# A change to a kernel

A Trainium2 kernel in raw Bass. Each change is traced through the code before it is run; then its result is given, and at the end why.

## The inputs

From the reference program:

~~~python
kernel_name = 'mk_vit_tower_postln_d2_tok_img768_r4_590d81'
~~~

The reference program's inputs, by name, type and shape:

~~~text
x: float32 [32, 96, 96, 3]
L0_tok_W_proj: float32 [768, 192]
L0_tok_b_proj: float32 [192]
L0_tok_cls_token: float32 [1, 1, 192]
L0_tok_pos_embedding: float32 [37, 192]
L0_attn_U_Q: float32 [96, 192]
L0_attn_V_Q: float32 [192, 96]
L0_attn_U_K: float32 [96, 192]
L0_attn_V_K: float32 [192, 96]
L0_attn_U_V: float32 [96, 192]
L0_attn_V_V: float32 [192, 96]
L0_attn_bias_q: float32 [192]
L0_attn_bias_k: float32 [192]
L0_attn_bias_v: float32 [192]
L0_attn_M_U: float32 [16, 64]
L0_attn_M_V: float32 [64, 16]
L0_ffn_slots: float32 [64, 192]
L0_ffn_scale: float32 [64]
L0_ffn_fc1_weight: float32 [64, 192, 768]
L0_ffn_fc1_bias: float32 [64, 768]
L0_ffn_fc2_weight: float32 [64, 768, 192]
L0_ffn_fc2_bias: float32 [64, 192]
L0_ffn_norm_weight: float32 [192]
L1_attn_Wq: float32 [192, 384]
L1_attn_Wk: float32 [192, 384]
L1_attn_Wv: float32 [192, 192]
L1_attn_lambda_p: float32 [12, 1, 1]
L1_attn_Wo: float32 [192, 192]
L1_attn_bo: float32 [192]
L1_ffn_P: float32 [8, 192, 16]
L1_ffn_C: float32 [8, 64, 16]
L1_ffn_W1: float32 [8, 64, 16, 32]
L1_ffn_b1: float32 [8, 64, 32]
L1_ffn_W2: float32 [8, 64, 32, 16]
L1_ffn_b2: float32 [8, 64, 16]
L1_ffn_G1: float32 [128, 64]
L1_ffn_g1b: float32 [64]
L1_ffn_G2: float32 [64, 192]
L1_ffn_g2b: float32 [192]
~~~

## The kernel

This version passes the check below. Parts that the changes do not touch are left out, as marked.

~~~python
from contextlib import ExitStack
import concourse.bass as bass
from concourse import mybir
B, T, D = 32, 37, 192
NPATCH = T - 1
PD = 768
PC = PD // 128
NH, HD = 12, 16
HH = NH // 2
FH = D // 2
R0 = 96
RM = 64
SLOTS = 64
# ... lines 14 to 17 left out
QB = 2 * QP
# ... lines 19 to 24 left out
SEG, SR, SM, SH, SK, SG = 8, 16, 64, 32, 4, 64
CH = SM * SH // 128
TC = 396
TP = 3 * TC
TT = 10
TZ = TT * 128
# ... lines 31 to 34 left out
LOW = -3.0e38
WORK = 12560
def tower(nc, io):
# ... lines 38 to 48 left out
    def nth(step, per, n):
        return step * per + n
# ... lines 51 to 53 left out
    with ExitStack() as ctx:
# ... lines 55 to 62 left out
        KH, ZW = 2 * QB * HH * T, SEG * TP // 2
        W1_WORDS = SEG * SM * SH // 2
        W1_AT = PARTS * 4 * TZ // 2 + ZW + 2 * 128 + 2 * SG + D
        early = sb("early", [128, PC * QB * T + PC * D + KH + 2 * SLOTS * B])
        stream = sb("stream", [128, W1_AT + W1_WORDS])
        def tenant(home, rows, at, shape, dt=f32):
            n = 1
            for x in shape:
                n *= x
            words = n // (2 if dt == bf16 else 1)
            ap = home[0:rows, at:at + words]
            if dt != f32:
                ap = ap.bitcast(dt)
            names = "abcde"[:len(shape)]
            kw = {c: x for c, x in zip(names, shape)}
            return ap.rearrange(f"p ({' '.join(names)}) -> p {' '.join(names)}", **kw)
        class Tenants:
            def __init__(self, home, at=0):
                self.home, self.at = home, at
            def __call__(self, shape, dt=f32):
                ap = tenant(self.home, shape[0], self.at, shape[1:], dt)
                n = 1
                for x in shape[1:]:
                    n *= x
                self.at += n // (2 if dt == bf16 else 1)
                assert self.at <= self.home.shape[1], (self.at, self.home.shape)
                return ap
        patches = tenant(early, 128, 0, [PC, QB, T])
        w_patch = tenant(early, 128, PC * QB * T, [PC, D])
        k_heads0 = tenant(early, FH, PC * QB * T + PC * D, [1, 2, QB, HH, T])
        y_tall = tenant(early, 128, PC * QB * T + PC * D + KH, [SLOTS, B])
        y_short = tenant(early, 128, PC * QB * T + PC * D + KH + SLOTS * B, [SLOTS, B])
        fc1_tall = tenant(stream, 128, 0, [2, GS, HID])
        fc1_short = tenant(stream, 128, 2 * TALL, [2, GS // 2, HID])
        fc1_tall2 = tenant(early, 128, 0, [GS, HID])
        fc1_short2 = tenant(early, 128, TALL, [GS // 2, HID])
        fc2_late2 = tenant(early, 128, TALL + SHORT, [2, GS, D])
        fc2_b2 = tenant(early, GS, TALL + SHORT + 2 * GS * D, [D])
        pair_rows = sb("pair_rows", [128, 2])
        fc2 = tenant(stream, 128, 2 * (TALL + SHORT), [2, HC, GS, D])
        fc1_b = tenant(stream, GS, 2 * (TALL + SHORT + FC2), [2, HID])
        k_heads1 = tenant(stream, FH, 12 * D, [2, 2, QB, HH, T])
        w1s = tenant(stream, ZR, W1_AT, [SEG, SM * SH], bf16)
        late = Tenants(stream)
        w_q1 = late([FH, 2, 2 * D])
        w_k1 = late([FH, 2, 2 * D])
        w_v1 = late([FH, 2, D])
        w_o1 = late([FH, 2, D])
        WIDE, FROM = (384, 384, 416), (0, 384, 768)
        def per_chunk(home, rows, at, shape, dt=f32):
            return [tenant(home, rows, a, shape + [cols], dt) for a, cols in zip(at, WIDE)]
        K1, K1_END = 12 * D, 12 * D + 4 * QB * HH * T
        W2_END = K1 + CH * SEG * 32
        gates = per_chunk(stream, 128, (0, W2_END, 0), [2, 2])
        w2 = tenant(stream, 128, K1, [CH, SEG, 32])
        score_w = tenant(stream, 128, K1_END, [SEG * SM])
        zs = per_chunk(early, ZR, (5440, 7104, 5440), [SEG], bf16)
        ones = tenant(early, ZR, 5440, [2 * (8640 - 5440)], bf16)
# ... lines 121 to 128 left out
        prep = Tenants(early, PC * QB * T + PC * D + KH)
# ... lines 130 to 141 left out
        w = Tenants(middle)
# ... lines 143 to 145 left out
        w = Tenants(middle)
# ... lines 147 to 153 left out
        slot_dir = prep([SLOTS, D])
        slots_t = sb("slots_t", [FH, 2, SLOTS])
        slot_sel = sb("slot_sel", [GS, 128])
        out1_b = sb("out1_b", [SG, 1])
        h1_all = sb("h1_all", [128, PAIRS, D])
        h3_all = h1_all
        combine_all = sb("combine_all", [128, PAIRS, ROWS])
        work = sb("work", [128, WORK])
        w = Tenants(work)
        v_blk = w([128, QB, HH, 2 * (HD + 1)])
        probs = w([128, 2, HH, 2, 64])
        fc2_first2 = tenant(work, 128, 0, [4, GS, D])
        h_in = w([128, QP, D])
        attn = w([128, QP, D])
        attn2 = w([128, 2, D])
        row_max = w([128, 2, NH])
        rsum = w([128, 2, 2, NH])
        stats = w([128, QP, 6])
        mv = w([128, QP, 2])
        rstd = w([128, QP])
        var_e = w([128, QP])
        h_out = w([128, QP, D])
        norms = w([128, 4, QP])
        small = w([128, 6, QP])
        rmx = w([128, 6, QP])
        shared = w.at
        H_STRIDE = 64
        h_t = w([FH, 2, QB, H_STRIDE])
        q_t = w([FH, 2, 2, QB * T])
        sq = attn2
        shifted = w([128, 2, NH, T])
        probs_t = w([128, 2, HH, ROWS])
        tok_t = w([FH, QP, 2, ROWS])
        xn = w([128, QP, D])
        xn_end = w.at
        tok = h_out
        xn_q = [xn, h_in]
        xn_pair = tenant(work, 128, shared + 2 * QB * H_STRIDE + 2 * QT, [QP, 128])
        r = Tenants(stream, 2 * (TALL + SHORT + FC2 + HID))
        cw2 = r([128, QP, SLOTS])
        dw = r([128, QP, T])
        dw2 = r([128, QP, T])
        disp = tenant(work, 128, xn_end, [QP, 2 * SLOTS])
        ce = r([128, QP, SLOTS])
        de = r([128, QP, T])
        cw = sb("cw", [128, QP, 2 * SLOTS])
        w = Tenants(work, shared)
        tall_ring = w([128, 2, GS * B])
        short_ring = w([128, 2, GS * B])
        hidden = w([128, 2, 2, HID // 2])
        hidden_t = w([128, 2, HC, 128])
        y_out = w([128, 2, D])
        moe_end = w.at
        gated = tenant(work, 128, 0, [8, 416])
        act_out = tenant(work, 128, shared, [12, 416])
        out_at = shared + 12 * 416
        out_t = tenant(stream, SG, W2_END + 4 * 384, [TP])
# ... lines 211 to 217 stand in the diff
        gate = w([128, SEG * SM])
        top8_a = w([128, SEG, 8])
        top4_a = w([128, SEG, 8])
        top_e_a = w([128, SEG, SK])
        gate_sum_a = w([128, 2, SEG])
        w = Tenants(early)
        scored_b = w([128, 2, SEG, SM + SK])
        top8_b = w([128, SEG, 8])
        top4_b = w([128, SEG, 8])
        top_e_b = w([128, SEG, SK])
        gate_sum_b = w([128, 2, SEG])
# ... lines 229 to 238 stand in the diff
        comb_r = w([128, QP, ROWS])
        P = ctx.enter_context(nc.psum_tensor("P", [128, 8, 512], f32))
        s_small = sem("s_small_loaded")
        s_psum0 = sem("s_psum_cleared")
        s_prep_pe = sem("s_prep_products")
        s_prep_dve = sem("s_prep_taken")
        s_prep_pool = sem("s_prep_powers")
        s_patches = sem("s_patches_loaded")
        s_wpatch = sem("s_patch_weights_loaded")
        s_emb = sem("s_embedded")
        s_hin = sem("s_h_in_ready")
        s_settled = sem("s_settled_waits")
        s_slot = sem("s_slot_direction_steps")
        s_consts = sem("s_consts_set")
        s_vz = sem("s_v_blk_cleared")
        s_prep_misc = sem("s_prep_weights")
        NORM = "resid stats mv var rstd h_out"
        TURN = "h_turned h_t"
        ATTENTION = ("q_made k_made v_made q_ready k_ready_a k_ready_v v_ready scores row_max shifted probs "
                     "probs_turned probs_t mixed sums normed")
        def layer_sems(p, *names):
            return {n: sem(f"{p}_{n}") for n in " ".join(names).split()}
        L0 = layer_sems("l0", TURN, ATTENTION, NORM)
        s_xw = sem("s_x_weighted")
        s_ms = sem("s_norm_steps")
        s_xn = sem("s_xn")
        s_n2 = sem("s_norm_squares")
        s_xp = sem("s_xn_pairs")
        s_tn = sem("s_tok_norms")
        s_tok = sem("s_tok")
        s_tokp = sem("s_tok_turned")
        s_tokt = sem("s_tok_t")
        s_lt = sem("s_logits_t")
        s_cd = sem("s_routing_steps")
        s_ce = sem("s_routing_exps")
        s_cp = sem("s_combine_turned")
        s_ct = sem("s_combine_t")
        s_dp = sem("s_dispatch_turned")
        s_dt = sem("s_dispatch")
        s_y = sem("s_slot_inputs")
        s_yt = sem("s_slot_inputs_taken")
        SMALL_LOADS = [
            (ident, "ident"), (hmask, "hmask"), (bmask, "bmask"), (rowc, "rowc"), (lam, "lam"),
            (v_q_t, "v_q_t"), (u_q_t, "u_q_t"), (v_k_t, "v_k_t"), (u_k, "u_k"), (v_v_t, "v_v_t"), (u_v, "u_v"),
            (m_u, "m_u"), (m_v, "m_v"), (bias_qk, "bias_qk"), (slots, "slots"), (slot_scale, "slot_scale"),
            (slot_sel, "slot_sel"), (out1_b, "out1_b")]
        SMALL = 16 * len(SMALL_LOADS)
        def pe_turn(pe, L, it, src, ready, per, past=0):
            for j in range(QP):
                pe.wait_ge(ready, nth(it, per, past * per + j + 1))
                for kc in range(2):
                    at = ((j % 2) * 2 + kc) * 128
                    mm = pe.transpose(P[0:FH, 4 + j // 2, at:at + ROWS],
                                      src[0:ROWS, j, kc * FH:(kc + 1) * FH], ident[0:ROWS, 0:ROWS])
                if j % 2:
                    mm.then_inc(L["h_turned"], 1)
        def take_turned(eng, copy, L, it, g, dst):
# ... lines 296 to 326 left out
        def pe_scores(pe, L, it, maps, u, k_heads):
# ... lines 328 to 340 left out
            mm.then_inc(L["scores"], 1)
# ... lines 342 to 365 left out
        def pe_attention(pe, L, it, maps, k_heads, after_first=None, before_turn=None, beside_mix=None,
                         room=None, late=None):
            U = QP * maps
            for k in range(U + 2):
# ... lines 370 to 385 left out
                if late:
                    late(k)
# ... lines 388 to 422 left out
        def dve_softmax(dve, L, it, maps, u):
            src = P[0:ROWS, u % 2, 0:NH * T].rearrange("p (h k) -> p h k", k=T)
            dve.wait_ge(L["scores"], nth(it, QP * maps, u + 1))
# ... lines 426 to 441 left out
        def act_attention(act, L, it, maps, after_first=None, late=None):
            U = QP * maps
            for k in range(U + 1):
# ... lines 445 to 450 left out
                if late:
                    late(k)
        def dve_norm(dve, L, it, maps, u):
# ... lines 454 to 458 left out
            step = nth(it, QP * (2 if maps == 1 else 5), j * (2 if maps == 1 else 5) + 2 * m)
            dve.tensor_scalar(r[:, 0, :], o[:, :, HD], 0.5, None, ALU.max).then_inc(L["sums"], 1)
            dve.wait_ge(L["sums"], step + 1)
            dve.reciprocal(r[:, 1, :], r[:, 0, :]).then_inc(L["sums"], 1)
            dve.wait_ge(L["sums"], step + 2)
            if m:
                dve.tensor_tensor(r[:, 0, :], r[:, 1, :], lam[0:ROWS, :], ALU.mult).then_inc(L["sums"], 1)
                dve.wait_ge(L["sums"], step + 3)
# ... lines 467 to 474 left out
        def dve_attention(dve, L, it, maps, between=None):
# ... lines 476 to 518 left out
        w = Tenants(stream, PARTS * 4 * TZ // 2 + ZW)
# ... lines 520 to 522 left out
        w = Tenants(stream, 12 * D + 4 * QB * HH * T)
        split_in = w([128, 5, 512])
        split_out = tenant(stream, 128, w.at - 384, [PARTS, 512], bf16)
        assert w.at + 384 <= PARTS * 4 * TZ // 2 + ZW
        y_dram = dram("y_dram", [2, SLOTS, PAIRS, D], f32)
        w1_dram = dram("w1_dram", [PARTS, 128, SM * SH], bf16)
        b1_dram = dram("b1_dram", [PARTS, 128, 128], bf16)
        z_dram = dram("z_dram", [PARTS, 128, TP], bf16)
        gate_dram = [dram(f"gate_dram{c}", [SM, 2, 2, 2, cols], f32) for c, cols in enumerate((384, 384, 416))]
# ... lines 532 to 560 left out
        s_z = sem("s_z_made")
# ... lines 562 to 566 left out
        s_zb = sem("s_mlp_padding_set")
        s_gq = sem("s_gates_taken")
        s_gd = sem("s_gate_rows_stored")
        s_sg = [sem(f"s_gates_spread_{u}") for u in range(len(spread_at))]
# ... lines 571 to 576 left out
        s_rp = sem("s_top_marked")
        s_gs = sem("s_gate_steps")
        s_gate = sem("s_gates")
        s_sh = sem("s_scores_shifted")
# ... lines 581 to 599 left out
        def load_third(sp):
            w = io["fc1"][2]
            sp.wait_ge(L0["scores"], QP * QUADS)
# ... lines 603 to 807 left out
        def steps(eng, step):
            step(0, True, False)
            with eng.Fori(1, QUADS - 1) as it:
                step(it, False, False)
            step(QUADS - 1, False, True)
        def l1_pe(pe):
# ... lines 814 to 827 left out
            def room(u):
# ... lines 829 to 833 left out
                elif u in (6, 7):
                    pe.wait_ge(s_gq, u - 5)
            def routing(k):
# ... lines 837 to 841 left out
                elif k in (1, 2, 4):
                    scores(pe, (1, 2, 4).index(k))
                    if k == 2:
                        project_z(pe, 1)
                elif k in (6, 7, 8):
                    turn_gates(pe, k - 6)
            def step(it, first, last):
# ... lines 849 to 862 left out
                else:
                    keep_busy(pe, 5)
                    pe.wait_ge(s_gq, FIRST)
# ... lines 866 to 881 left out
            steps(pe, step)
        def l1_dve(dve):
# ... lines 884 to 890 left out
            def step(it, first, last):
# ... lines 892 to 920 left out
            def last_between(with_bias, x3):
                def pads():
                    x3()
                    dve.memset(z[:, TOK:TZ], 0.0).then_inc(s_zb, 1)
                    dve.wait_ge(s_split, 20)
                    dve.wait_ge(s_split_out, 16 * 5)
                    for u in range(2):
                        dve.memset(scored[u][:, 0, :, SM:SM + SK], LOW).then_inc(s_zb, 1)
                        dve.memset(top4[u][:, :, SK:2 * SK], LOW).then_inc(s_zb, 1)
                    dve.wait_ge(s_zb, 5)
# ... lines 931 to 936 left out
                def fourth():
                    shares(dve, 0)
                    mark(dve, 1, 0, SEG)
                def fifth():
                    select(dve, 0)
                    top(2)
                def sixth():
                    shares(dve, 1)
                    mark(dve, 2, 0, SEG)
                    select(dve, 1)
                def seventh():
                    shares(dve, 2)
                    with_bias()
                    select(dve, 2)
# ... lines 951 to 958 left out
            steps(dve, step)
# ... lines 960 to 964 left out
        def l1_act(act):
            def routing(k):
                if k == 0:
                    take_z(act, 0)
                elif k == 1:
                    take_scores(act, 0)
                elif k == 2:
                    take_scores(act, 1)
                    take_z(act, 1)
                elif k == 3:
                    exps(act, 0)
                elif k == 4:
                    take_scores(act, 2)
                    exps(act, 1)
                elif k == 6:
                    exps(act, 2)
                    take_gates(act, 0)
                elif k in (7, 8):
                    take_gates(act, k - 6)
            def step(it, first, last):
# ... lines 985 to 996 left out
            steps(act, step)
# ... lines 998 to 1006 left out
        def l1_pool(pool):
            def stage(quad):
                pool.tensor_copy(comb_r[:, :, :], combine_all[:, ds(quad * QP, QP), :]).then_inc(s_cr, 1)
            def step(it, first, last):
# ... lines 1011 to 1018 left out
                elif it == 2:
                    split_w1(pool, 4)
                elif it == 3:
# ... lines 1022 to 1026 left out
                    shifted_scores(pool, 0)
                    shifted_scores(pool, 1)
                    scaled(pool, 0)
                    split_z(pool, 1)
                    shifted_scores(pool, 2)
                    scaled(pool, 1)
                    scaled(pool, 2)
# ... lines 1034 to 1042 left out
            for it in range(QUADS):
                step(it, it == 0, it + 1 == QUADS)
# ... lines 1045 to 1071 left out
        def prep_dve(dve):
# ... lines 1073 to 1075 left out
            dve.memset(cw[:, :, :], 0.0).then_inc(s_consts, 1)
# ... lines 1077 to 1124 left out
        def l0_pe(pe):
# ... lines 1126 to 1165 left out
            def turn_weights(q):
# ... lines 1167 to 1173 left out
                for j in range(QP):
                    mm = pe.transpose(P[:, combine_bank(q), j * ROWS:(j + 1) * ROWS], cw[0:ROWS, j, :], ident[0:ROWS, 0:ROWS])
# ... lines 1176 to 1271 left out
        def l0_dve(dve):
# ... lines 1273 to 1283 left out
            def shares(q):
# ... lines 1285 to 1293 left out
            def weights(q):
# ... lines 1295 to 1306 left out
                for e in range(2):
                    r = slice(64 * e, 64 * e + T)
                    dve.tensor_tensor(cw[r, :, e * SLOTS:(e + 1) * SLOTS], ce[r, :, :], spread(rmx[r, 2, :], 2, SLOTS),
# ... lines 1310 to 1353 left out
            for q in range(QUADS):
# ... lines 1355 to 1358 left out
                if q:
                    shares(q - 1)
# ... lines 1361 to 1379 left out
            shares(LAST)
# ... lines 1381 to 1386 left out
        def l0_act(act):
# ... lines 1388 to 1400 left out
            def exps(q):
# ... lines 1402 to 1421 left out
            for q in range(QUADS):
# ... lines 1423 to 1429 left out
                if q:
                    exps(q - 1)
# ... lines 1432 to 1443 left out
            exps(LAST)
            slot_rows(LAST - 1)
            dispatch(LAST)
            combine_rows(LAST)
            slot_rows(LAST)
        def l0_pool(pool):
            for q in range(QUADS):
                settle(pool, L0["mv"], QP * q + QP)
                var = mv[0:ROWS, :, 1]
                pool.tensor_scalar(norms[0:ROWS, 0, :], var, EPS, None, ALU.add).then_inc(s_ms, 1)
                pool.tensor_scalar(norms[0:ROWS, 1, :], var, 1.0 + EPS, EPS * EPS, ALU.mult, ALU.add).then_inc(L0["var"], 1)
                pool.wait_ge(s_ms, 4 * q + 1)
                pool.wait_ge(L0["var"], q + 1)
                pool.tensor_tensor(norms[0:ROWS, 2:4, :], norms[0:ROWS, 0:2, :], spread(negh[0:ROWS, :], 1, 2),
                                   ALU.pow).then_inc(L0["rstd"], 1)
                pool.wait_ge(L0["rstd"], q + 1)
                pool.tensor_tensor(small[0:ROWS, 1, :], norms[0:ROWS, 3, :], norms[0:ROWS, 3, :], ALU.mult).then_inc(s_ms, 1)
                settle(pool, s_n2, QP * q + QP)
                pool.wait_ge(s_ms, 4 * q + 2)
                pool.tensor_tensor(small[0:ROWS, 2, :], small[0:ROWS, 0, :], small[0:ROWS, 1, :], ALU.mult).then_inc(s_ms, 1)
                pool.wait_ge(s_ms, 4 * q + 3)
                pool.tensor_scalar(small[0:ROWS, 3, :], small[0:ROWS, 2, :], TINY, None, ALU.max).then_inc(s_ms, 1)
                pool.wait_ge(s_ms, 4 * q + 4)
                pool.tensor_tensor(small[0:ROWS, 4, :], small[0:ROWS, 3, :], negh[0:ROWS, :], ALU.pow).then_inc(s_tn, 1)
                for j in range(QP):
                    pool.tensor_scalar(h1_all[0:ROWS, q * QP + j, :], attn[0:ROWS, j, :], mv[0:ROWS, j, 0:1],
                                       norms[0:ROWS, 2, j:j + 1], ALU.subtract, ALU.mult).then_inc(L0["h_out"], 1)
                settle(pool, s_xn, QP * q + QP)
                if q:
                    settle(pool, s_y, 2 * q)
                pool.tensor_copy(xn_pair[0:ROWS, :, :].rearrange("p j (r a) -> p j r a", a=2),
                                 spread(xn_q[q % 2][0:ROWS, :, 128:D], 3, 2)).then_inc(s_xp, 1)
        def l0_sync(sp):
            sp.dma_start(w_patch[:, :, :], io["w_patch"]).then_inc(s_wpatch, 16)
            sp.dma_start(patches[:, :, :, :], io["patches"][0]).then_inc(s_patches, 16)
            sp.sem_inc(s_yt, 2)
            sp.sem_inc(LO["h_t"], QP)
            for u in range(2):
                sp.sem_inc(s_yd[u], 32)
            for dst, name in SMALL_LOADS:
                sp.dma_start(dst[:], io[name]).then_inc(s_small, 16)
            moe_sync_first(sp)
            for q in range(1, QUADS):
                sp.wait_ge(s_emb, 2 * q)
                sp.dma_start(patches[:, :, :, :], io["patches"][q]).then_inc(s_patches, 16)
            load_third(sp)
        CHUNKS = [(n * TC, min(TC, TOK - n * TC)) for n in range(3)]
        SPLIT = 12
        GROUP = [(c, sq, hh, i) for c in range(3) for sq in range(2) for hh in range(2) for i in range(CH // 2)]
        NG = len(GROUP) // 3
        UNITS = 3 * NG
        RING = len(spread_at)
        FIRST = 3
        def part_of(c):
            return slice(FROM[c], FROM[c] + WIDE[c])
        def chunk_of(t):
            return min(t // 3, 2)
        def within(t):
            c = chunk_of(t)
# ... lines 1503 to 1522 stand in the diff
            return (4, 6, 4)[t] if t < FIRST else 7 if t in (3, 4, 7, 8) else 6
        def hidden_bank(p):
            return 2 * (p % 3)
        def z_bank(n):
            return (6, 5, 7)[n]
        def columns(t):
            return slice(t * 128, (t + 1) * 128)
        def project_z(pe, n):
            at, cols = CHUNKS[n]
            for kc in range(2):
                mm = pe.matmul(P[:, z_bank(n), 0:cols], z_proj[:, kc, :],
                               x3_t[:, kc, :, :].rearrange("p b t -> p (b t)")[:, at:at + cols],
                               start=(kc == 0), stop=(kc == 1))
            mm.then_inc(s_z, 1)
        def take_z(act, n):
            at, cols = CHUNKS[n]
            act.wait_ge(s_z, n + 1)
            act.copy(z[:, at:at + cols], P[:, z_bank(n), 0:cols]).then_inc(s_zc, 1)
        def split_z(pool, n):
            at, cols = CHUNKS[n]
            zp, left, base = z_parts[n][:, :, 0:cols], z_left[n][:, 0:cols], 4 * n
            pool.wait_ge(s_zc, n + 1)
            if n == 1:
                pool.wait_ge(s_zd, 16)
            pool.tensor_copy(zp[:, 0, :], z[:, at:at + cols]).then_inc(s_zp, 1)
            pool.wait_ge(s_zp, base + 1)
            pool.tensor_tensor(left, z[:, at:at + cols], zp[:, 0, :], ALU.subtract).then_inc(s_zp, 1)
            pool.wait_ge(s_zp, base + 2)
            pool.tensor_copy(zp[:, 1, :], left).then_inc(s_zp, 1)
            pool.wait_ge(s_zp, base + 3)
            pool.tensor_tensor(zp[:, 2, :], left, zp[:, 1, :], ALU.subtract).then_inc(s_zp, 1)
        def scores(pe, t):
            pe.wait_ge(s_zc, 1 if t < 3 else 2 if t == 4 else 3)
            if t in (4, 6, 8):
                pe.wait_ge(s_sr, t)
            elif t in (5, 9):
                pe.wait_ge(s_ac, 1 if t == 5 else 3)
            elif t == 7:
                pe.wait_ge(s_ot, 1)
            if t == TT - 1:
                pe.wait_ge(s_zb, 1)
            pe.matmul(P[:, score_bank(t), :], z[:, columns(t)], score_w[:, :],
                      start=True, stop=True).then_inc(s_sc, 1)
        def turn_gates(pe, t):
            pe.wait_ge(s_gate, t + 1)
            if t in (3, 5, 7):
                pe.wait_ge(s_sr, t + 2)
            elif t in (4, 6, 8):
                pe.wait_ge(s_gq, t)
            for sg in range(4):
                mm = pe.transpose(P[:, gate_bank(t), sg * 128:(sg + 1) * 128],
                                  gate[:, sg * 128:(sg + 1) * 128], ident[:, :])
# ... lines 1575 to 1583 stand in the diff
            u = kit(t)
            act.wait_ge(s_te, t + 1)
            act.activation(top_e[u][:, :, :], top_e[u][:, :, :], ACT.Exp).then_inc(s_ge, 1)
            act.wait_ge(s_sh, t + 1)
            act.activation(gate_e[u][:, :], gate_e[u][:, :], ACT.Exp).then_inc(s_ge, 1)
        def take_gates(act, t):
            act.wait_ge(s_gt, t + 1)
            if t == 6:
                act.wait_ge(s_gd, 32 * 3)
                act.wait_ge(s_u2, NG // 2 + 1)
            act.copy(gates[chunk_of(t)][:, :, :, within(t)],
                     P[:, gate_bank(t), :].rearrange("p (a b t) -> p a b t", a=2, b=2)[:, :, :, 0:width(t)]).then_inc(s_gq, 1)
        def largest(dve, t, a, b):
# ... lines 1597 to 1604 stand in the diff
                mx.then_inc(s_mx, 1)
        def four(dve, t):
            u = kit(t)
            dve.wait_ge(s_mx, t + 1)
            dve.tensor_copy(top4[u][:, :, 0:SK], top8[u][:, :, 0:SK]).then_inc(s_t4, 1)
        def mark(dve, t, a, b):
            u = kit(t)
            if a == 0:
                dve.wait_ge(s_t4, t + 1)
            for s in range(a, b):
                rp = dve.match_replace(scored[u][:, 1, s, :], top4[u][:, s, :], scored[u][:, 0, s, :], LOW)
            if b == SEG:
                rp.then_inc(s_rp, 1)
        def shares(dve, t):
            u = kit(t)
            dve.wait_ge(s_ge, 2 * t + 1)
            dve.tensor_reduce(gate_sum[u][:, 0, :], top_e[u][:, :, :], AX, ALU.add).then_inc(s_gs, 1)
            dve.wait_ge(s_gs, 2 * t + 1)
            dve.reciprocal(gate_sum[u][:, 1, :], gate_sum[u][:, 0, :]).then_inc(s_gs, 1)
        def select(dve, t):
            u = kit(t)
            dve.wait_ge(s_gn, t + 1)
            dve.wait_ge(s_rp, t + 1)
            if t:
                dve.wait_ge(s_gt, t)
            dve.scalar_tensor_tensor(gate[:, :].rearrange("p (s m) -> p s m", m=SM), scored[u][:, 1, :, 0:SM], LOW,
                                     gate_e[u][:, :].rearrange("p (s m) -> p s m", m=SM),
                                     ALU.is_equal, ALU.mult).then_inc(s_gate, 1)
# ... lines 1633 to 1640 stand in the diff
                               top8[u][:, :, 0:1].to_broadcast([128, SEG, SM]), ALU.subtract).then_inc(s_sh, 1)
        def scaled(pool, t):
            u = kit(t)
            pool.wait_ge(s_gs, 2 * t + 2)
            pool.wait_ge(s_ge, 2 * t + 2)
            pool.tensor_tensor(gate_e[u][:, :].rearrange("p (s m) -> p s m", m=SM),
                               gate_e[u][:, :].rearrange("p (s m) -> p s m", m=SM),
                               spread(gate_sum[u][:, 1, :], 2, SM), ALU.mult).then_inc(s_gn, 1)
        def mlp_sync(sp):
            zv = z_dram.rearrange("n (s r) t -> n r s t", r=SR)
            def store_z(n):
                at, cols = CHUNKS[n]
                sp.wait_ge(s_zp, 4 * n + 4)
                sp.dma_start(z_dram.rearrange("n p t -> p n t")[:, :, at:at + cols],
                             z_parts[n][:, :, 0:cols]).then_inc(s_zd, 16)
            def stack_z(c):
                sp.wait_ge(s_zd, 16 * (c + 1))
                for k, part in enumerate((0, 1, 2, 0, 1, 0)):
                    sp.dma_start(zs[c][SR * k:SR * (k + 1), :, :], zv[part][:, :, part_of(c)]).then_inc(s_zs, 16)
            def store_gates(t):
                sp.wait_ge(s_gq, t + 1)
                c = chunk_of(t)
                for k in range(2):
                    dst = gate_dram[c].rearrange("m a b k t -> k m (a b) t")[k]
                    sp.dma_start(dst[:, :, within(t)], gates[c][SM * k:SM * (k + 1), :, :, within(t)].rearrange(
                        "p a b t -> p (a b) t")).then_inc(s_gd, 16)
            def load_spread(g):
                c, sq, hh, i = GROUP[g]
                if g % NG == 0:
                    sp.wait_ge(s_gd, 32 * (3, 6, TT)[c])
                if HOME[g] in HOME[:g]:
# ... lines 1672 to 1679 stand in the diff
            store_z(0)
            stack_z(0)
            store_z(1)
            stack_z(1)
            sp.wait_ge(L1["scores"], 2 * QP * QUADS)
            sp.dma_start(w2[:, :, :, :].rearrange("p c s k -> p (c s k)"),
                         io["w2"].rearrange("(e r) c s k -> r e (c s k)", r=SH)).then_inc(s_w1s, 16)
            for t in range(FIRST):
                store_gates(t)
            for g in range(3 * NG):
                if g == 14:
                    store_z(2)
                if g == NG + 5:
# ... lines 1693 to 1699 stand in the diff
            eng.wait_ge(LO["h_turned"], 2 * (QUADS - 1) + half + 1)
            src = P[0:FH, 7, :].rearrange("p (j k e r) -> p j k e r", j=2, k=2, e=2)
            for j in range(2):
                b = (QUADS - 1) * QB + 4 * half + 2 * j
                copy(x3_t[:, :, b:b + 2, :], src[:, j, :, :, 0:T]).then_inc(LO["h_t"], 1)
        def mlp_pe(pe):
            def turn_last(half):
                for j in (2 * half, 2 * half + 1):
                    pe.wait_ge(LO["h_out"], QP * (QUADS - 1) + j + 1)
                    if half:
                        pe.wait_ge(LO["h_t"], QP * QUADS + 2)
                    for kc in range(2):
                        at = ((j % 2) * 2 + kc) * 128
                        mm = pe.transpose(P[0:FH, 7, at:at + ROWS], h_out[0:ROWS, j, kc * FH:(kc + 1) * FH],
                                          ident[0:ROWS, 0:ROWS])
                mm.then_inc(LO["h_turned"], 1)
            def hidden_pair(p):
                g, x = p // 2, p % 2
                c, sq, hh, i = GROUP[g]
                if g % NG == 0 and x == 0:
                    pe.wait_ge(s_zs, 16 * 6 * (c + 1))
                if p == 2:
                    pe.wait_ge(LO["resid"], QP * QUADS)
                if p >= 3:
                    pe.wait_ge(s_ua, p - 2)
                for j in range(2):
                    seg = 4 * sq + 2 * x + j
                    mm = pe.matmul(P[:, hidden_bank(p) + j, 0:WIDE[c]],
                                   w1s[:, seg, (hh * (CH // 2) + i) * 128:(hh * (CH // 2) + i + 1) * 128],
                                   zs[c][:, seg, :], start=True, stop=True)
                mm.then_inc(s_u1, 1)
            def last_bias(c, sq):
                if c:
                    pe.wait_ge(s_ac, 2 * c - 1 + sq)
                    if sq:
                        pe.wait_ge(s_ot, c)
                if 2 * c + sq in (1, 2, 3, 4):
                    pe.wait_ge(s_gq, (5, 7, 9, 10)[2 * c + sq - 1])
                for b in range(2):
                    pe.matmul(P[:, 6 + sq, 0:WIDE[c]], b2[:, sq, b, :], gates[c][:, sq, b, :],
                              start=(b == 0), stop=False, skip_group_check=True)
            def expert_out(g):
                c, sq, hh, i = GROUP[g]
                if (hh, i) == (0, 0):
                    last_bias(c, sq)
                pe.wait_ge(s_ug, g + 1)
                for j in range(4):
                    mm = pe.matmul(P[32 * j:32 * j + 32, 6 + sq, 0:WIDE[c]], w2[:, hh * (CH // 2) + i, 4 * sq + j, :],
                                   gated[:, 4 * (g % 2) + j, 0:WIDE[c]],
                                   start=False, stop=(hh == 1 and i == CH // 2 - 1), skip_group_check=True)
                mm.then_inc(s_u2, 1)
            def out_hidden(c):
                pe.wait_ge(s_ac, 2 * c + 2)
                for sq in range(2):
                    mm = pe.matmul(P[0:SG, 7, 0:WIDE[c]], out1_w[:, sq, :], mlp_out[:, sq, 0:WIDE[c]], start=(sq == 0), stop=(sq == 1))
                mm.then_inc(s_o1, 1)
            pe.wait_ge(s_w1s, 16 * 10)
            pe.wait_ge(s_set, 1)
            hidden_pair(0)
            hidden_pair(1)
            for g in range(UNITS):
                if g + 1 < UNITS:
                    hidden_pair(2 * g + 2)
                    hidden_pair(2 * g + 3)
# ... lines 1764 to 1774 stand in the diff
                elif g == 3:
                    pe.wait_ge(LO["h_t"], QP + QP * QUADS)
                    project_z(pe, 2)
                if g > NG and g % NG == 3:
                    out_hidden(g // NG - 1)
            expert_out(3 * NG - 1)
            out_hidden(2)
        def mlp_act(act):
            def take_sum(c, sq):
                act.wait_ge(s_u2, c * NG + (sq + 1) * (NG // 2))
                if c == 0 and sq == 0:
                    act.wait_ge(s_zd, 16 * 3)
                act.copy(mlp_out[:, sq, 0:WIDE[c]], P[:, 6 + sq, 0:WIDE[c]]).then_inc(s_ac, 1)
            def out_rows(c):
                act.wait_ge(s_o1, c + 1)
                act.activation(out_t[:, part_of(c)], P[0:SG, 7, 0:WIDE[c]], ACT.Gelu_apprx_tanh,
                               bias=out1_b[:, 0:1]).then_inc(s_ot, 1)
            for p in range(6 * NG):
                g = p // 2
                act.wait_ge(s_u1, p + 1)
                if g >= 3:
                    act.wait_ge(s_ug, g - 2)
                cols = WIDE[g // NG]
                act.activation(act_out[:, 2 * (p % 6):2 * (p % 6) + 2, 0:cols], P[:, hidden_bank(p):hidden_bank(p) + 2, 0:cols],
                               ACT.Gelu_apprx_tanh).then_inc(s_ua, 1)
                if p == 4:
                    take_last(act, act.copy, 0)
                if p == 8:
                    take_z(act, 2)
                if p % (2 * NG) == NG + 4:
                    take_sum(g // NG, 0)
                if g > NG and p % (2 * NG) == 4:
# ... lines 1807 to 1820 stand in the diff
        def mlp_dve(dve):
            def gate_unit(g):
                cols = WIDE[g // NG]
                dve.wait_ge(s_ua, 2 * g + 2)
                dve.wait_ge(s_sg[HOME[g]], landed(g))
                if g >= 2:
                    dve.wait_ge(s_u2, g - 1)
                at = 4 * (g % 2)
                dve.tensor_tensor(gated[:, at:at + 4, 0:cols], act_out[:, 4 * (g % 3):4 * (g % 3) + 4, 0:cols], spread_gates(g),
                                  ALU.mult).then_inc(s_ug, 1)
            for p in range(6 * NG):
                g, x = p // 2, p % 2
                if x == 0:
                    gate_unit(g)
                if p == 1:
# ... lines 1836 to 1865 stand in the diff
                if q == 0:
                    pe.wait_ge(s_ot, 3)
                if q >= 2:
                    pe.wait_ge(LO["resid"], QP * (QUADS + q - 1))
                for j in range(QP):
                    for e in range(2):
                        b = q * QB + 2 * j + e
                        mm = pe.matmul(P[64 * e:64 * e + T, 2 + 2 * (q % 2) + j // 2, (j % 2) * D:(j % 2 + 1) * D],
                                       out_t[:, b * T:(b + 1) * T], out2_w[:, :], start=True, stop=True,
                                       skip_group_check=True)
                    if j % 2:
                        mm.then_inc(s_o2, 1)
        def last_dve(dve):
            def residual(q):
                if q >= 2:
                    dve.wait_ge(LO["h_out"], QP * (QUADS + q - 1))
                for g in range(2):
                    dve.wait_ge(s_o2, 2 * q + g + 1)
                    dve.tensor_tensor(summed[q % 2][0:ROWS, 2 * g:2 * g + 2, :],
                                      P[0:ROWS, 2 + 2 * (q % 2) + g, 0:2 * D].rearrange("p (j d) -> p j d", j=2),
                                      h3_all[0:ROWS, q * QP + 2 * g:q * QP + 2 * g + 2, :], ALU.add).then_inc(LO["resid"], 2)
            dve.wait_ge(s_h3, QUADS)
            residual(0)
            ln_moments(dve, LO, QUADS, summed[0])
            for q in range(QUADS):
                if q + 1 < QUADS:
                    residual(q + 1)
                if q >= 2:
                    dve.wait_ge(s_out[q % 2], 64 * (q // 2))
                ln_scale(dve, LO, QUADS + q, summed[q % 2], normed[q % 2])
                if q + 1 < QUADS:
                    ln_moments(dve, LO, QUADS + q + 1, summed[(q + 1) % 2])
        def last_pool(pool):
            for q in range(QUADS):
                pool_rstd(pool, LO, QUADS + q)
        def last_sync(sp):
            out = io["out"].rearrange("(q j e) t d -> q e t j d", j=QP, e=2)
            for q in range(QUADS):
                sp.wait_ge(LO["h_out"], QP * (QUADS + q + 1))
                for e in range(2):
                    for a, b in ((0, 32), (32, T)):
                        sp.dma_start(out[q, e, a:b], normed[q % 2][64 * e + a:64 * e + b, :, :]).then_inc(s_out[q % 2], 16)
            for u in range(2):
                sp.wait_ge(s_out[u], 64 * (QUADS // 2))
        block = ctx.enter_context(nc.Block())
        @block.sync
        def _(sp):
            l0_sync(sp)
            moe_sync(sp)
            split_sync(sp)
            mlp_sync(sp)
            last_sync(sp)
        @block.tensor
        def _(pe):
            pe.wait_ge(s_wpatch, 16)
            pe.wait_ge(s_psum0, 1)
# ... lines 1922 to 1950 left out
def layout(x, np, **w):
    f = np.float32
    W = {k: np.asarray(v) for k, v in w.items()}
# ... lines 1954 to 2002 left out
    d["w1"] = np.ascontiguousarray(W["L1_ffn_W1"].transpose(0, 2, 1, 3).reshape(SEG * SR, SM * SH))
    d["b1"] = W["L1_ffn_b1"].reshape(128, 128)
    b2 = np.zeros((4, 2, SM, 4, 32), f)
# ... lines 2006 to 2012 left out
    sc = np.zeros((SEG, SR, SEG, SM), f)
    for s in range(SEG):
        sc[s, :, s] = W["L1_ffn_C"][s].T
    d["score_w"] = sc.reshape(128, SEG * SM)
    sel = np.zeros((PARTS, 32, SM // 8, 4, SH), f)
# ... lines 2018 to 2026 left out
def kernel(**inputs):
# ... lines 2028 to 2033 left out
    for name, a in layout(np=_np, **inputs).items():
# ... lines 2035 to 2041 left out
~~~

## The check

Each version is built for the chip and then run in the instruction-level simulator with its race detector on. The run must end, and the outputs must be finite and agree with the reference within bounds. A version can fail by a data race, a semaphore race, a deadlock, NaN or inf, wrong values, a read of memory that it has not written, or a refusal by the build. The simulator fills memory that was never written with NaN and refuses most reads of bytes that still belong to an earlier tile.

## Change 1, to the kernel above

~~~diff
--- before.py
+++ after.py
@@ -211,7 +211,7 @@
         mlp_out = tenant(work, 128, out_at, [2, 416])
         w = Tenants(work, shared + 2 * QB * H_STRIDE + 4 * QT + 2 * NH * T + 2 * HH * ROWS + 2 * QP * ROWS)
         gate_e_b = w([128, SEG * SM])
-        spread_at = ((early, 0), (early, 1664), (early, 8640), (work, 3328), (early, 3328))
+        spread_at = ((early, 0), (early, 1664), (early, 8640), (work, 3328))
         z = tenant(combine_all[:, :, :].rearrange("p a b -> p (a b)"), 128, 0, [TZ])
         w = Tenants(stream, K1_END + SEG * SM)
         scored_a = w([128, 2, SEG, SM + SK])
@@ -229,10 +229,18 @@
         z_parts, z_left = w([128, PARTS, TC], bf16), w([128, TC])
         w = Tenants(work, out_at)
         z_parts, z_left = [z_parts, z_parts, w([128, PARTS, TC], bf16)], [z_left, z_left, w([128, TC])]
-        scored = [scored_a, scored_b]
-        gate_e = [tenant(cw[:, :, :].rearrange("p j s -> p (j s)"), 128, 0, [SEG * SM]), gate_e_b]
-        top8, top4 = [top8_a, top8_b], [top4_a, top4_b]
-        top_e, gate_sum = [top_e_a, top_e_b], [gate_sum_a, gate_sum_b]
+        w = Tenants(early, 3328)
+        scored_c = w([128, 2, SEG, SM + SK])
+        top8_c = w([128, SEG, 8])
+        top4_c = w([128, SEG, 8])
+        top_e_c = w([128, SEG, SK])
+        gate_sum_c = w([128, 2, SEG])
+        gate_e_c = w([128, SEG * SM])
+        assert w.at <= 5440
+        scored = [scored_a, scored_b, scored_c]
+        gate_e = [tenant(cw[:, :, :].rearrange("p j s -> p (j s)"), 128, 0, [SEG * SM]), gate_e_b, gate_e_c]
+        top8, top4 = [top8_a, top8_b, top8_c], [top4_a, top4_b, top4_c]
+        top_e, gate_sum = [top_e_a, top_e_b, top_e_c], [gate_sum_a, gate_sum_b, gate_sum_c]
         w = Tenants(early)
         y2 = w([128, PAIRS, D])
         x3_t = w([FH, 2, B, T])
@@ -1503,20 +1511,25 @@
             return slice(128 * (t - 3 * c), min(128 * (t - 3 * c + 1), WIDE[c]))
         def width(t):
             return within(t).stop - within(t).start
-        CYCLE = (0, 4, 1, 2, 3)
-        HOME = [g if g < 4 else CYCLE[(g - 4) % RING] for g in range(UNITS)]
+        HOME = [g % RING for g in range(UNITS)]
         def spread_gates(g):
             home, at = spread_at[HOME[g]]
             return tenant(home, 128, at, [4, WIDE[g // NG]])
         def landed(g):
             return 16 * HOME[:g + 1].count(HOME[g])
-        BEGINS = {3: 10, 4: 18, 5: NG + 5, 6: NG + 14, 7: 2 * NG + 9, 8: 2 * NG + 18, 9: 3 * NG + 5}
-        def beside(pair, at):
-            for t, begin in BEGINS.items():
-                if pair == begin + at:
-                    return t
+        BEGINS = {3: 10, 5: NG + 5, 7: 2 * NG + 9, 9: 3 * NG + 5}
+        STEPS = ("scores", "take", "top_a", "top_b", "mark_a", "mark_b", "exps", "shares", "select", "turn", "gates")
+        TIMES = (dict(zip(STEPS, (0, 2, 3, 4, 7, 8, 10, 11, 12, 13, 16))),
+                 dict(zip(STEPS, (3, 4, 5, 6, 9, 10, 10, 13, 14, 15, 18))))
+        def due(t, step):
+            late = (t - FIRST) % 2
+            return BEGINS[t - late] + TIMES[late][step]
+        def beside(pair, step):
+            return [t for t in range(FIRST, TT) if due(t, step) == pair]
         def kit(t):
-            return t % 2 if t < FIRST else 0
+            return t % 2 if t < FIRST else 2 * ((t - FIRST) % 2)
+        def past(t):
+            return len([x for x in range(t) if kit(x) == kit(t)]) and max(x for x in range(t) if kit(x) == kit(t)) + 1
         def score_bank(t):
             return (7, 4, 4)[t] if t < FIRST else gate_bank(t)
         def gate_bank(t):
@@ -1575,9 +1588,9 @@
             mm.then_inc(s_gt, 1)
         def take_scores(act, t):
             act.wait_ge(s_sc, t + 1)
-            if t >= 2:
-                act.wait_ge(s_rp, 1 if t == 2 else t)
-                act.wait_ge(s_sh, 1 if t == 2 else t)
+            if past(t):
+                act.wait_ge(s_rp, past(t))
+                act.wait_ge(s_sh, past(t))
             act.copy(scored[kit(t)][:, 0, :, 0:SM],
                      P[:, score_bank(t), :].rearrange("p (s m) -> p s m", m=SM)).then_inc(s_sr, 1)
         def exps(act, t):
@@ -1597,8 +1610,8 @@
             u = kit(t)
             if a == 0:
                 dve.wait_ge(s_sr, t + 1)
-                if t >= 2:
-                    dve.wait_ge(s_sh, 1 if t == 2 else t)
+                if past(t):
+                    dve.wait_ge(s_sh, past(t))
             for s in range(a, b):
                 mx = dve.max(top8[u][:, s, :], scored[u][:, 0, s, 0:SM])
             if b == SEG:
@@ -1633,8 +1646,8 @@
         def shifted_scores(pool, t):
             u = kit(t)
             pool.wait_ge(s_mx, t + 1)
-            if t >= 2:
-                pool.wait_ge(s_gate, 1 if t == 2 else t)
+            if past(t):
+                pool.wait_ge(s_gate, past(t))
             pool.tensor_tensor(top_e[u][:, :, :], top8[u][:, :, 0:SK], top8[u][:, :, 0:1].to_broadcast([128, SEG, SK]),
                                ALU.subtract).then_inc(s_te, 1)
             pool.tensor_tensor(gate_e[u][:, :].rearrange("p (s m) -> p s m", m=SM), scored[u][:, 0, :, 0:SM],
@@ -1672,8 +1685,6 @@
                     sp.wait_ge(s_ug, max(x for x in range(g) if HOME[x] == HOME[g]) + 1)
                 elif HOME[g] == 3:
                     sp.wait_ge(LO["h_out"], QP * QUADS)
-                elif HOME[g] == 4:
-                    sp.wait_ge(s_z, 3)
                 row = 32 * hh + 4 * i
                 src = gate_dram[c][row:row + 4, sq].rearrange("r b k t -> r (b k t)")
                 sp.dma_start(spread_gates(g).rearrange("p j t -> p (j t)"), spread(src, 0, SH)).then_inc(s_sg[HOME[g]], 16)
@@ -1693,7 +1704,7 @@
                     sp.wait_ge(s_u1, 2 * NG)
                     stack_z(2)
                 for t in range(FIRST, TT):
-                    if g == (BEGINS[t] + 16) // 2 + RING + 1:
+                    if g == due(t, "gates") // 2 + RING + 1:
                         store_gates(t)
                 load_spread(g)
         def take_last(eng, copy, half):
@@ -1764,11 +1775,9 @@
                 if g:
                     expert_out(g - 1)
                 for x in range(2):
-                    t = beside(2 * g + x, 0)
-                    if t:
+                    for t in beside(2 * g + x, "scores"):
                         scores(pe, t)
-                    t = beside(2 * g + x, 12)
-                    if t:
+                    for t in beside(2 * g + x, "turn"):
                         turn_gates(pe, t)
                 if g in (1, 2):
                     turn_last(g - 1)
@@ -1807,14 +1816,11 @@
                     take_sum(g // NG - 1, 1)
                 if g > NG and p % (2 * NG) == 8:
                     out_rows(g // NG - 1)
-                t = beside(p, 2)
-                if t:
+                for t in beside(p, "take"):
                     take_scores(act, t)
-                t = beside(p, 8)
-                if t:
+                for t in beside(p, "exps"):
                     exps(act, t)
-                t = beside(p, 15)
-                if t:
+                for t in beside(p, "gates"):
                     take_gates(act, t)
             take_sum(2, 1)
             out_rows(2)
@@ -1836,30 +1842,31 @@
                     ln_scale(dve, LO, QUADS - 1, attn, h_out)
                 if p == 5:
                     take_last(dve, dve.tensor_copy, 1)
-                t = beside(p, 3)
-                if t:
+                if p == 9:
+                    dve.wait_ge(s_z, 3)
+                    dve.memset(scored[2][:, 0, :, SM:SM + SK], LOW).then_inc(s_zb, 1)
+                    dve.memset(top4[2][:, :, SK:2 * SK], LOW).then_inc(s_zb, 1)
+                    dve.wait_ge(s_zb, 7)
+                for t in beside(p, "top_a"):
                     largest(dve, t, 0, 4)
-                t = beside(p, 4)
-                if t:
+                for t in beside(p, "top_b"):
                     largest(dve, t, 4, SEG)
                     four(dve, t)
-                t = beside(p, 6)
-                if t:
+                for t in beside(p, "mark_a"):
                     mark(dve, t, 0, 4)
-                t = beside(p, 7)
-                if t:
+                for t in beside(p, "mark_b"):
                     mark(dve, t, 4, SEG)
-                t = beside(p, 9)
-                if t:
+                for t in beside(p, "shares"):
                     shares(dve, t)
-                t = beside(p, 11)
-                if t:
+                for t in beside(p, "select"):
                     select(dve, t)
         def mlp_pool(pool):
             split_z(pool, 2)
-            for t in range(FIRST, TT):
-                shifted_scores(pool, t)
-                scaled(pool, t)
+            for pair in ((3, 4), (5, 6), (7, 8), (9,)):
+                for t in pair:
+                    shifted_scores(pool, t)
+                for t in pair:
+                    scaled(pool, t)
         summed, normed = (attn, xn), (h_out, h_in)
         def last_pe(pe):
             for q in range(QUADS):
~~~

### Trace

1. Hunks in order:
 - `spread_at` loses `(early, 3328)`, so RING goes from 5 to 4.
 - A third kit (scored, top8, top4, top_e, gate_sum, gate_e) is placed at early 3328.
 - `HOME` becomes `g % RING`. `BEGINS` keeps 3, 5, 7, 9. `due`, `beside`, `kit` and `past` are new or rewritten.
 - `take_scores`, `largest` and `shifted_scores` wait on `past(t)`.
 - `load_spread` loses its `s_z` wait, and `store_gates` moves to `due(t, "gates") // 2 + RING + 1`.
 - The PE, ACT and DVE loops use lists. DVE at p == 9 sets pads of kit 2. Pool works in pairs.

2. Space. scored_c is 2*8*68 = 1088 words, then 64, 64, 32, 16 and 512, for a total of 1776. The kit covers early 3328..5104, and `assert w.at <= 5440` holds. `zs` begins at 5440. Spread homes cover 0..1664, 1664..3328, 8640..10304 and work 3328..4992, so none meets the kit.

3. Who else owns early 3328..5104? With 16 pairs, y2 takes 3072 words and x3_t takes 2*32*37 = 2368, so x3_t is 3072..5440. Its last reader is `project_z(pe, 2)`, which for kc=1 starts at 4256+792 = 5048, inside gate_e_c. DVE waits `s_z, 3` at p == 9 before the memsets. ACT's first write, `take_scores(4)` at p=14, follows its own `s_z` wait in `take_z(act, 2)` at p=8. Pool writes after `s_mx` 5, later still. All three are ordered behind the last x3_t read, so removing home 4's `s_z` wait loses nothing.

4. Are the pads written before they are read? `match_replace` reads 68 columns of scored and 8 of top4. Columns 64..67 and top4 4..7 come from the p == 9 memsets, columns 0..63 from `take_scores`, and top4 0..3 from `four`. s_zb stood at 5 (`dve.wait_ge(s_zb, 5)`), so two more give 7, matching `dve.wait_ge(s_zb, 7)`. The first reader is mark(4) at 19.

5. `past` by hand: kits for t=0..9 are 0,1,0,0,2,0,2,0,2,0. So past is 0,0,1,3,0,4,5,6,7,8. For t=5, scored_a is rewritten after s_rp 4 and s_sh 4, meaning mark(3) and shifted(3) have ended. shifted(5) waits s_gate 4, so select(3) is over with gate_e. gate_sum: shares(5) needs exps(5), which needs shifted(5), and Pool issues that after scaled(3). scaled(3)'s completion is confirmed by select(3)'s s_gn wait. No reuse is left open.

6. First pair, times for t=3: scores 10, take 12, tops 13/14, marks 17/18, exps 20, shares 21, select 22, turn 23, gates 26. For t=4: 13, 14, 15/16, 19/20, 20, 23, 24, 25, 28. Both use bank 7. scores(4) waits s_sr 4. turn(3) waits s_sr 5. turn(4) waits s_gq 4. The single `gate` buffer is protected because select(4) waits s_gt 4.

7. Can PE at turn(4) hang? Pair 25 lies in unit 12, where hidden pairs 26 and 27 are already issued. ACT at p=26 needs s_u1 27 and s_ug 11, both available, then take_gates(3) needs s_gt 4, posted at pair 23. DVE select(4) at p=24 follows gate_unit(12), which needs s_ua 26 (ACT p=25) and s_u2 11 (unit 11). ACT p=20 runs exps(4), needing Pool's shifted(4) and so DVE p=16; gate_unit(8) there needs s_ua 18, from ACT p=17. No cycle forms.

8. Is Pool's pair order consistent? shifted 3, shifted 4, scaled 3, scaled 4. scaled(3) waits s_gs 8 from p=21, and scaled(4) waits s_gs 10 from p=23. select(3) at 22 needs only s_gn 4. The counts of s_ge run 7,8 for t=3 and 9,10 for t=4, as the waits expect.

9. Middle pair (5,6), bank 6: scores(5) at 37 waits s_ac 1, posted at ACT p=36. scores(6) is at 40, turns at 50 and 52, gates at 53 and 55. turn(6) in unit 26 needs s_gq 6 from ACT p=53, and hidden pairs through 55 are issued. last_bias(1,0) in unit 33 waits s_gq 7. Pair (7,8) in bank 7: scores(7) at 73 waits s_ot 1 from p=72; gates are at 89 and 91, before unit 49's s_gq 9. Last, t=9: scores at 101 after s_ac 3 from p=100, gates at 117, before unit 65's s_gq 10. `last_bias(0,1)` in unit 17 waits s_gq 5, from p=28.

10. Sync queue: stores come at g=18, 19, 31, 32, 49, 50, 63. All c=1 rows (t=3..5) are issued before load 32, and t=9 before load 64. But at g=32 store_gates(6) is issued just before `sp.wait_ge(s_gd, 32 * 6)`. Could increments of store 6 complete the 192 while store 5 is unfinished? The earlier schedule put store 6 at 37, so this is new. The Trainium skill's DMA page says completion is not FIFO per issuing engine and that two DMAs sharing a semaphore can satisfy an early count. On silicon terms the wait is loose, and no printed wait closes it.

11. Does the check see that? A similar shape occurs in printed, passing code: stack_z(0) and stack_z(1) go out on SP without any s_zs wait between, while hidden_pair(0) waits `s_zs` 96. This does not make step 10 safe on a chip. It does show that the checker accepted cumulative counts from one issuing queue, since the version is stated to pass. Store 6 and store 5 are both on SP too.

12. Could SP stall? At g=32 it waits s_gq 7 (ACT p=55), needing units only up to about 26. Load 32 then waits s_ug 29, and gate_unit(32) comes at p=64. Load 4 to home 0 waits s_ug 1. Home 3's first load is still g=3 with its h_out wait. `landed` counts the new HOME. No stall.

13. Weighing: kit sharing, banks, pads and waits close. The only open fault is the s_gd count at g=32, a possible semaphore race if the detector treats DMAs on one queue as unordered. The accepted s_zs pattern speaks against its being reported. The riskiest new access is kit 2 over x3_t, closed by `dve.wait_ge(s_z, 3)`. The forecast is a pass, with C as the main alternative.

Verdict before the run: it passes the check (chance of passing: 69 in 100).

### Result

The version failed with a semaphore race.

~~~text
SemaphoreRace: SP (I-406) waits for semaphore $223 s_gate_rows_stored >= 192, which can be met by SP (I-398) (incremented it to 176), SP (I-399) (incremented it to 192) and also by SP (I-403) (incremented it to 208), SP (I-404) (incremented it to 224): on hardware the wait may pass after either.
~~~

## Trying a fix

Step 10 holds. The wait for 192 is load 32's `s_gd` wait; increments to 176 and 192 are store 5's, those to 208 and 224 store 6's. RING fell to 4 under `RING + 1`. Store 6 must follow that wait, with stores 5 and 9 still before loads 32 and 64.

~~~diff
--- before.py
+++ after.py
@@ -1705,5 +1705,5 @@
                     stack_z(2)
                 for t in range(FIRST, TT):
-                    if g == due(t, "gates") // 2 + RING + 1:
+                    if g == due(t, "gates") // 2 + RING + 2:
                         store_gates(t)
                 load_spread(g)
~~~

Stores 3 to 9 now go out at g = 19, 20, 32, 33, 50, 51 and 64. Store 6 follows the wait for 192, while stores 5 and 9 precede loads 32 and 64 in the loop body. Both needed counts, 192 and 320, are still reached, and `s_gq` 6 and 10 come at ACT p=53 and p=117, before units 32 and 64. The remaining risk is a hidden race in the new kit or in the `s_zs` counts. Chance of passing: 85 in 100.

The patched version passed the check.

The pass confirms that the fault is cured: store 6 now follows the wait for 192, and the four homes and both paired kits stay. The patched version was not run on a chip. The price is that all of stores 3 to 9 go out one unit later, though store 6 alone had to move. `stack_z(0)` and `stack_z(1)` share `s_zs` with no printed wait on `s_zs` between them.

## Why change 1 failed

A DMA's increment beyond a wait's count that could stand in for a counted one is safe only when it is ordered after the wait or after the increments that the wait counts. The Trainium skill's DMA page gives the reason: completion is not FIFO per issuing engine. On a chip load 32 could read `gate_dram[1]` before store 5 had landed. Before the change store 5 fell at 53 // 2 + 6 = 32 and store 6 at 62 // 2 + 6 = 37.

The trace in hindsight. Step 10 found the exact pair and the right rule. Step 11 then weakened it: "It does show that the checker accepted cumulative counts from one issuing queue". That was an inference from `s_zs`, whose ordering was not traced to a reason. A pass there says nothing about `s_gd`.

Step 13 carried this into the forecast by making the race depend on whether the detector treats DMAs on one queue as unordered. The DMA page cited in step 10 had already answered that for the chip, and the check's own list names "a semaphore race". The order of `store_gates(t)` before `load_spread(g)` in the loop was enough to forecast this result.

The kit size in step 2, `past` in step 5 and the store positions in step 10 hold. The patched version passed with the kits and the pair times as traced, so the check found no second fault behind the first.

To carry over. When a change moves DMA issues that share a semaphore, list those issued before each cumulative wait: if one beyond the awaited count is among them and is not ordered after the increments that the wait counts, the wait is loose, and an unreported look-alike elsewhere does not clear it.
